# A change to a kernel

A Trainium2 kernel in Tile. Each change is traced through the code before it is run; then its result is given, and at the end why.

## The inputs

From the reference program:

~~~python
kernel_name = 'mk_flamingo_gated_d1_seqx_r4_5f5b74'
~~~

The reference program's inputs, by name, type and shape:

~~~text
x: float32 [4, 512, 512]
ctx_2048: float32 [4, 1024, 512]
g_xattn: float32 [1]
g_ffn: float32 [1]
L0_xattn_Wq: float32 [512, 512]
L0_xattn_bq: float32 [512]
L0_xattn_Wkv: float32 [512, 1024]
L0_xattn_bkv: float32 [1024]
L0_xattn_Wp: float32 [512, 512]
L0_xattn_bp: float32 [512]
L0_ffn_w1: float32 [2048, 512]
L0_ffn_b1: float32 [2048]
L0_ffn_ln_g: float32 [2048]
L0_ffn_ln_b: float32 [2048]
L0_ffn_w2: float32 [512, 2048]
L0_ffn_b2: float32 [512]
~~~

## The kernel

This version passes the check below.

~~~python
import math
from contextlib import ExitStack
import concourse.bass as bass
import concourse.tile as tile
from concourse import mybir
from concourse._compat import with_exitstack
from concourse.masks import make_identity
F32 = mybir.dt.float32
BF16 = mybir.dt.bfloat16
F16 = mybir.dt.float16
I16 = mybir.dt.int16
AF = mybir.ActivationFunctionType
ALU = mybir.AluOpType
AX = mybir.AxisListType
PSUM = bass.MemoryType.PSUM
DRAM = bass.MemoryType.DRAM
P = 128
EPS = 1e-5
MAGIC = 12582912.0
LN255 = math.log(255.0)
INT_STEP = 2.0**-24
@with_exitstack
def flamingo_kernel(
    ctx: ExitStack,
    tc: tile.TileContext,
    x: bass.AP,
    cond: bass.AP,
    g_xattn: bass.AP,
    g_ffn: bass.AP,
    wq: bass.AP,
    bq: bass.AP,
    wkv: bass.AP,
    bkv: bass.AP,
    wp: bass.AP,
    bp: bass.AP,
    w1: bass.AP,
    b1: bass.AP,
    ln_g: bass.AP,
    ln_b: bass.AP,
    w2: bass.AP,
    b2: bass.AP,
    out: bass.AP,
):
    nc = tc.nc
    x = x.flatten_outer_dims()
    cond = cond.flatten_outer_dims()
    out = out.flatten_outer_dims()
    NQ, C = x.shape
    NK = cond.shape[0]
    H, HD = 16, 32
    INNER = w1.shape[0]
    QT, KT, CC, IC = NQ // P, NK // P, C // P, INNER // P
    HPG = P // HD
    NG = H // HPG
    QSCALE = 1.0 / math.sqrt(HD)
    def row(v, width):
        return v.rearrange("(a w) -> a w", a=1).broadcast_to([P, width])
    keep = ctx.enter_context(tc.tile_pool(name="keep", bufs=1))
    dram = ctx.enter_context(tc.tile_pool(name="dram", bufs=1, space=DRAM))
    ident = keep.tile([P, P], F32, name="ident")
    make_identity(nc, ident)
    ident_b = keep.tile([P, P], BF16, name="ident_b")
    nc.vector.tensor_copy(ident_b, ident)
    ones = keep.tile([P, P], F32, name="ones")
    nc.vector.memset(ones, 1.0)
    fold = keep.tile([P, P], F32, name="fold")
    nc.vector.memset(fold, 0.0)
    for a in range(HPG):
        for b in range(HPG):
            r0 = a * HD
            nc.vector.tensor_copy(
                fold[r0 : r0 + HD, b * HD : (b + 1) * HD], ident[r0 : r0 + HD, r0 : r0 + HD]
            )
    eps = keep.tile([P, 1], F32, name="eps")
    nc.vector.memset(eps, EPS)
    tg1 = keep.tile([P, 1], F32, name="tg1")
    nc.sync.dma_start(tg1, row(g_xattn, 1))
    tg2 = keep.tile([P, 1], F32, name="tg2")
    nc.sync.dma_start(tg2, row(g_ffn, 1))
    nc.scalar.activation(tg1, tg1, AF.Tanh)
    nc.scalar.activation(tg2, tg2, AF.Tanh)
    sq = keep.tile([P, QT, H], F32, name="sq")
    nsq = keep.tile([P, QT, H], F32, name="nsq")
    sv = keep.tile([P, NG], F32, name="sv")
    rowsum = keep.tile([P, QT, H], F32, name="rowsum")
    W3 = 3 * C + HD
    q3d = dram.tile([NQ, W3], BF16, name="q3d")
    k3d = dram.tile([NK, W3], BF16, name="k3d")
    od = dram.tile([C, NQ], F32, name="od")
    def rstd_of(pool, var, scale=1.0):
        r = pool.tile([P, 1], F32, tag="rstd", name="rstd")
        nc.scalar.activation(r, var, AF.Sqrt, bias=eps, scale=scale)
        nc.vector.reciprocal(r, r)
        return r
    def stats_of(pool, t, n):
        st = pool.tile([P, n // 512, nc.vector.BN_STATS_DIM], F32, tag=f"st{n}", name="st")
        for i in range(n // 512):
            nc.vector.bn_stats(st[:, i, :], t[:, i * 512 : (i + 1) * 512])
        mv = pool.tile([P, nc.vector.BN_AGGR_DIM], F32, tag="mv", name="mv")
        nc.vector.bn_aggr(mv, st)
        return mv
    def round_to(dst, src):
        nc.vector.tensor_scalar(dst, src, MAGIC, MAGIC, ALU.add, ALU.subtract)
    with tc.tile_pool(name="ints", bufs=1) as ints:
        vq = ints.tile([P, KT, C], F16, name="vq")
        def integers(pool, f, scale):
            f3 = f.rearrange("p (h d) -> p h d", d=HD)
            amax = pool.tile([P, H], F32, tag="amax", name="amax")
            nc.vector.tensor_reduce(amax, f3, AX.X, ALU.max, apply_absolute_value=True)
            nc.vector.tensor_scalar(scale, amax, 1.0 / 127.0, 1e-8, ALU.mult, ALU.max)
            inv = pool.tile([P, H], F32, tag="inv", name="inv")
            nc.vector.reciprocal(inv, scale)
            nc.vector.tensor_tensor(f3, f3, inv.unsqueeze(2).to_broadcast([P, H, HD]), ALU.mult)
        def transposed(pool, t, psum):
            pt = psum.tile([P, CC, P], F32, tag="tr", name="tr")
            for c in range(CC):
                nc.tensor.transpose(pt[:, c, :], t[:, c * P : (c + 1) * P], ident)
            tT = pool.tile([P, CC, P], F32, tag="tT", name="tT")
            nc.scalar.copy(tT, pt)
            return tT
        def heads3(ap):
            return ap.rearrange("p (h d) -> p h d", d=HD)
        with tc.tile_pool(name="pw", bufs=1) as pw, tc.tile_pool(
            name="pp", bufs=2
        ) as pp, tc.tile_pool(name="pl", bufs=3) as pl, tc.tile_pool(
            name="ps", bufs=2, space=PSUM
        ) as ps:
            wq_sb = pw.tile([P, CC, C], F32, name="wq_sb")
            nc.sync.dma_start(wq_sb, wq.rearrange("(c p) n -> p c n", p=P))
            wkv_sb = pw.tile([P, CC, 2 * C], F32, name="wkv_sb")
            nc.scalar.dma_start(wkv_sb, wkv.rearrange("(c p) n -> p c n", p=P))
            bq_sb = pw.tile([P, C], F32, name="bq_sb")
            nc.scalar.dma_start(bq_sb, row(bq, C))
            bkv_sb = pw.tile([P, 2 * C], F32, name="bkv_sb")
            nc.scalar.dma_start(bkv_sb, row(bkv, 2 * C))
            nc.vector.tensor_scalar(bq_sb, bq_sb, QSCALE, None, ALU.mult)
            rows3 = [pw.tile([P, W3], BF16, name=f"rows3_{n}") for n in range(4)]
            for r3 in rows3:
                nc.gpsimd.memset(r3[:, 3 * C :], 0.0)
            def parts(r3):
                return r3[:, : 3 * C].rearrange("p (h n d) -> p h n d", n=3, d=HD)
            for t in range(QT):
                xt = pl.tile([P, C], F32, tag="in", name="xt")
                nc.sync.dma_start(xt, x[t * P : (t + 1) * P, :])
                mv = stats_of(pp, xt, C)
                r = rstd_of(pp, mv[:, 1:2])
                xn = pp.tile([P, C], F32, name="xn")
                nc.vector.tensor_scalar(xn, xt, mv[:, 0:1], r, ALU.subtract, ALU.mult)
                xT = transposed(pp, xn, ps)
                acc = ps.tile([P, C], F32, tag="mm", name="qacc")
                for c in range(CC):
                    nc.tensor.matmul(
                        acc, xT[:, c, :], wq_sb[:, c, :], start=(c == 0), stop=(c == CC - 1)
                    )
                qf = pp.tile([P, C], F32, tag="f", name="qf")
                nc.vector.scalar_tensor_tensor(qf, acc, QSCALE, bq_sb, ALU.mult, ALU.add)
                integers(pp, qf, sq[:, t, :])
                r3 = rows3[t % 4]
                r4 = parts(r3)
                round_to(r4[:, :, 0, :], heads3(qf))
                for n in (1, 2):
                    nc.gpsimd.tensor_copy(r4[:, :, n, :], r4[:, :, 0, :])
                nc.sync.dma_start(q3d[t * P : (t + 1) * P, :], r3)
            nc.vector.tensor_scalar(nsq, sq, -1.0, None, ALU.mult)
            vf = pw.tile([P, KT, C], F32, name="vf")
            VR = 8
            vm = pw.tile([P, C], F32, name="vm")
            for t in range(KT):
                ct = pl.tile([P, C], F32, tag="in", name="ct")
                nc.sync.dma_start(ct, cond[t * P : (t + 1) * P, :])
                cT = transposed(pp, ct, ps)
                kacc = ps.tile([P, C], F32, tag="mm", name="kacc")
                for c in range(CC):
                    nc.tensor.matmul(
                        kacc, cT[:, c, :], wkv_sb[:, c, :C], start=(c == 0), stop=(c == CC - 1)
                    )
                vacc = ps.tile([P, C], F32, tag="mm", name="vacc")
                for c in range(CC):
                    nc.tensor.matmul(
                        vacc, cT[:, c, :], wkv_sb[:, c, C:], start=(c == 0), stop=(c == CC - 1)
                    )
                kf = pp.tile([P, C], F32, tag="f", name="kf")
                nc.vector.tensor_tensor(kf, kacc, bkv_sb[:, :C], ALU.add)
                nc.vector.tensor_tensor(vf[:, t, :], vacc, bkv_sb[:, C:], ALU.add)
                sk = pp.tile([P, H], F32, name="sk")
                integers(pp, kf, sk)
                round_to(kf, kf)
                kf3 = heads3(kf)
                nc.vector.tensor_tensor(
                    kf3, kf3, sk.unsqueeze(2).to_broadcast([P, H, HD]), ALU.mult
                )
                r3 = rows3[t % 4]
                r4 = parts(r3)
                nc.scalar.copy(r4[:, :, 0, :], kf3)
                nc.vector.tensor_tensor(kf3, kf3, r4[:, :, 0, :], ALU.subtract)
                nc.scalar.copy(r4[:, :, 1, :], kf3)
                nc.gpsimd.tensor_tensor(r4[:, :, 2, :], kf3, r4[:, :, 1, :], ALU.subtract)
                nc.sync.dma_start(k3d[t * P : (t + 1) * P, :], r3)
                if t % VR == VR - 1:
                    a = t - (VR - 1)
                    vr = vm if t < VR else pp.tile([P, C], F32, tag="f", name="vr")
                    nc.vector.tensor_reduce(
                        vr,
                        vf[:, a : a + VR, :].rearrange("p t c -> p c t"),
                        AX.X,
                        ALU.max,
                        apply_absolute_value=True,
                    )
                    if t >= VR:
                        nc.vector.tensor_tensor(vm, vm, vr, ALU.max)
            vmT = ps.tile([P, CC, P], F32, tag="tr", name="vmT")
            for c in range(CC):
                nc.tensor.transpose(vmT[:, c, :], vm[:, c * P : (c + 1) * P], ident)
            nc.vector.tensor_reduce(sv, vmT, AX.X, ALU.max)
            nc.vector.tensor_scalar(sv, sv, 1.0 / 127.0, 1e-8, ALU.mult, ALU.max)
            isv = pw.tile([P, CC], F32, name="isv")
            nc.vector.reciprocal(isv, sv)
            isv_w = pp.tile([P, CC, P], F32, tag="tT", name="isv_w")
            nc.vector.tensor_copy(isv_w, isv.unsqueeze(2).to_broadcast([P, CC, P]))
            isv_p = ps.tile([P, CC, P], F32, tag="tr", name="isv_p")
            for c in range(CC):
                nc.tensor.transpose(isv_p[:, c, :], isv_w[:, c, :], ident)
            isv_b = pw.tile([P, C], F32, name="isv_b")
            nc.scalar.copy(isv_b, isv_p.rearrange("p c n -> p (c n)"))
            for t in range(0, KT, 4):
                part = vf[:, t : t + 4, :]
                eng = nc.vector if t % 8 else nc.gpsimd
                eng.tensor_tensor(
                    part, part, isv_b.unsqueeze(1).to_broadcast([P, 4, C]), ALU.mult
                )
                round_to(vq[:, t : t + 4, :], part)
            nc.vector.tensor_scalar(sv, sv, 1.0 / INT_STEP, None, ALU.mult)
        CHUNKS = ((0, 1536), (1536, 1536), (3072, 1024))
        TG = 2
        K3 = 3 * HD
        with tc.tile_pool(name="ah", bufs=2) as ah, tc.tile_pool(
            name="as", bufs=2
        ) as asb, tc.tile_pool(name="ar", bufs=3) as ar, tc.tile_pool(
            name="at", bufs=5
        ) as at, tc.tile_pool(name="asc", bufs=2, space=PSUM) as asc, tc.tile_pool(
            name="aav", bufs=1, space=PSUM
        ) as aav:
            steps = [(h, t) for h in range(H) for t in range(QT)]
            live = {}
            heads = {}
            todo = []
            def load_head(h):
                k3T = ah.tile([P, 1, NK], BF16, name="k3T")
                nc.sync.dma_start_transpose(k3T, k3d[:, h * K3 : h * K3 + P])
                q3T = ah.tile([P, 1, NQ], BF16, name="q3T")
                nc.sync.dma_start_transpose(q3T, q3d[:, h * K3 : h * K3 + P])
                heads[h] = (k3T, q3T)
            def scores(i, n):
                h, t = steps[i]
                k3T, q3T = heads[h]
                if n == 0:
                    live[i] = (
                        asb.tile([P, NK], F32, name="s"),
                        ar.tile([P, len(CHUNKS)], F32, name="m3"),
                    )
                s, m3 = live[i]
                k0, w = CHUNKS[n]
                ps_s = asc.tile([P, CHUNKS[0][1]], F32, name="ps_s")
                for b in range(w // 512):
                    nc.tensor.matmul(
                        ps_s[:, b * 512 : (b + 1) * 512],
                        q3T[:K3, 0, t * P : (t + 1) * P],
                        k3T[:K3, 0, k0 + b * 512 : k0 + (b + 1) * 512],
                        start=True,
                        stop=True,
                    )
                nc.vector.tensor_scalar(
                    s[:, k0 : k0 + w], ps_s[:, :w], 1.0, m3[:, n - 1 : n] if n else None,
                    ALU.mult, ALU.max, accum_out=m3[:, n : n + 1],
                )
            def exps(i):
                h, t = steps[i]
                s, m3 = live.pop(i)
                nb = ar.tile([P, 1], F32, name="nb")
                nc.gpsimd.tensor_scalar(
                    nb, m3[:, len(CHUNKS) - 1 :], nsq[:, t, h : h + 1], LN255, ALU.mult, ALU.add
                )
                r = ar.tile([P, NK], I16, name="r")
                nc.scalar.activation(
                    r, s, AF.Exp, bias=nb, scale=sq[:, t, h : h + 1], accum_out=rowsum[:, t, h : h + 1]
                )
                if t % TG == 0:
                    heads["r", h, t // TG] = at.tile([P, TG, KT, P], F16, name="rT")
                rT = heads["r", h, t // TG]
                nc.sync.dma_start_transpose(rT[:, t % TG, :, :], r.bitcast(F16))
                if t % TG == TG - 1:
                    todo.append((i + 4, h, t // TG))
            def values(h, tg):
                rT = heads.pop(("r", h, tg))
                g, j = divmod(h, HPG)
                acc = aav.tile([P, TG * P], F32, name="acc")
                for kb in range(KT):
                    c = kb % HPG
                    nc.tensor.matmul(
                        acc[c * HD : (c + 1) * HD, :],
                        vq[:, kb, h * HD : (h + 1) * HD],
                        rT[:, :, kb, :],
                        start=(kb < HPG),
                        stop=(kb >= KT - HPG),
                        tile_position=(0, c * HD),
                    )
                    if kb < KT - 1:
                        yield
                accs = ar.tile([P, TG * P], F32, name="accs", bufs=2)
                nc.scalar.copy(accs, acc)
                four = aav.tile([P, TG * P], F32, name="four")
                nc.tensor.matmul(four, fold, accs, start=True, stop=True)
                rows = slice(j * HD, (j + 1) * HD)
                o = ar.tile([P, TG * P], F32, name="o", bufs=2)
                nc.scalar.activation(o[rows, :], four[rows, :], AF.Copy, scale=sv[rows, g : g + 1])
                nc.scalar.dma_start(
                    od[h * HD : (h + 1) * HD, tg * TG * P : (tg + 1) * TG * P], o[rows, :]
                )
                yield
            load_head(0)
            running = None
            for i in range(len(steps) + 10):
                if i < len(steps) and steps[i][1] == QT // 2 and steps[i][0] + 1 < H:
                    load_head(steps[i][0] + 1)
                for n in range(len(CHUNKS)):
                    if i < len(steps):
                        scores(i, n)
                    if n == 0 and 1 <= i <= len(steps):
                        exps(i - 1)
                    for _ in range(6):
                        if running is None and todo and todo[0][0] <= i:
                            running = values(*todo.pop(0)[1:])
                        if running is not None and next(running, "end") == "end":
                            running = None
            while todo or running is not None:
                if running is None:
                    running = values(*todo.pop(0)[1:])
                for _ in running:
                    pass
                running = None
    fw = ctx.enter_context(tc.tile_pool(name="fw", bufs=1))
    wp_sb = fw.tile([P, CC, C], F32, name="wp_sb")
    nc.scalar.dma_start(wp_sb, wp.rearrange("(c p) n -> p c n", p=P))
    vecs = {}
    for name, v, n in (
        ("bp", bp, C),
        ("b1", b1, INNER),
        ("lg", ln_g, INNER),
        ("lb", ln_b, INNER),
        ("b2", b2, C),
    ):
        vecs[name] = fw.tile([P, n], F32, name=f"{name}_sb")
        nc.scalar.dma_start(vecs[name], row(v, n))
    w1T = fw.tile([P, CC, INNER], BF16, name="w1T")
    w2T = fw.tile([P, IC, C], BF16, name="w2T")
    ws = fw.tile([P, 2], F32, name="ws")
    xqT = fw.tile([P, CC, NQ], BF16, name="xqT")
    dq1 = fw.tile([P, QT], F32, name="dq1")
    ps = ctx.enter_context(tc.tile_pool(name="fps", bufs=2, space=PSUM))
    with tc.tile_pool(name="wr", bufs=1) as wr:
        raw = [wr.tile([P, C * IC], F32, name=f"raw{n}") for n in range(2)]
        nc.sync.dma_start(
            raw[0].rearrange("p (o c) -> p o c", c=C), w1.rearrange("(o p) c -> p o c", p=P)
        )
        nc.sync.dma_start(
            raw[1].rearrange("p (o c) -> p o c", c=INNER), w2.rearrange("(o p) c -> p o c", p=P)
        )
        part = wr.tile([P, 2], F32, name="part")
        for n in range(2):
            sums = wr.tile([P, IC], F32, tag="sums", name="sums")
            nc.vector.tensor_reduce(
                sums,
                raw[n].rearrange("p (o c) -> p o c", c=C),
                AX.X,
                ALU.add,
                apply_absolute_value=True,
            )
            nc.vector.tensor_reduce(part[:, n : n + 1], sums, AX.X, ALU.add)
        tot = ps.tile([P, 2], F32, tag="tr", name="tot")
        nc.tensor.matmul(tot, ones, part, start=True, stop=True)
        nc.vector.tensor_scalar(ws, tot, 1.0 / (C * INNER), 1e-5, ALU.mult, ALU.max)
        iws = wr.tile([P, 2], F32, name="iws")
        nc.vector.reciprocal(iws, ws)
        def ternary(n):
            nc.vector.tensor_scalar(raw[n], raw[n], iws[:, n : n + 1], 1.0, ALU.mult, ALU.min)
            nc.vector.tensor_scalar(raw[n], raw[n], -1.0, MAGIC, ALU.max, ALU.add)
            w = wr.tile([P, C * IC], BF16, tag="wi", name=f"wi{n}")
            nc.vector.tensor_scalar(w, raw[n], MAGIC, None, ALU.subtract)
            return w
        wi = ternary(0)
        for c in range(CC):
            for o8 in range(IC // 8):
                pt = ps.tile([P, 8, P], BF16, tag="trb", name="ptw1")
                for o in range(8):
                    at = (o8 * 8 + o) * C + c * P
                    nc.tensor.transpose(pt[:, o, :], wi[:, at : at + P], ident_b)
                nc.scalar.copy(
                    w1T[:, c, o8 * 8 * P : (o8 + 1) * 8 * P], pt.rearrange("p o n -> p (o n)")
                )
        wi = ternary(1)
        for i2 in range(IC // 2):
            pt = ps.tile([P, 2, CC, P], BF16, tag="trb", name="ptw2")
            for i in range(2):
                for o in range(CC):
                    at = o * INNER + (i2 * 2 + i) * P
                    nc.tensor.transpose(pt[:, i, o, :], wi[:, at : at + P], ident_b)
            nc.scalar.copy(
                w2T[:, i2 * 2 : i2 * 2 + 2, :], pt.rearrange("p i o n -> p i (o n)")
            )
    x1 = fw.tile([P, QT, C], F32, name="x1")
    def act_quant(pool, f, n, w, dq, dst):
        ss = pool.tile([P, 1], F32, tag="ss", name="ss")
        nc.scalar.activation(dst, f, AF.Square, accum_out=ss)
        r = rstd_of(pool, ss, 1.0 / n)
        a = pool.tile([P, 1], F32, tag="a", name="a")
        nc.vector.tensor_reduce(a, f, AX.X, ALU.max, apply_absolute_value=True)
        nc.vector.tensor_scalar(a, a, r, 1e-5, ALU.mult, ALU.max)
        sc = pool.tile([P, 1], F32, tag="sc", name="sc")
        nc.vector.reciprocal(sc, a)
        nc.vector.tensor_scalar(sc, sc, 127.0, r, ALU.mult, ALU.mult)
        nc.vector.tensor_scalar(dq, a, 1.0 / 127.0, ws[:, w : w + 1], ALU.mult, ALU.mult)
        nc.vector.tensor_scalar(f, f, sc, MAGIC, ALU.mult, ALU.add)
        nc.vector.tensor_scalar(dst, f, MAGIC, None, ALU.subtract)
    with tc.tile_pool(name="fa", bufs=2) as fa:
        for t in range(QT):
            tok = slice(t * P, (t + 1) * P)
            xt = fa.tile([P, C], F32, name="xt2")
            nc.sync.dma_start(xt, x[tok, :])
            step = fa.tile([P, H], F32, name="step")
            nc.vector.reciprocal(step, rowsum[:, t, :])
            step_w = fa.tile([P, H, HD], F32, name="step_w")
            nc.vector.tensor_copy(step_w, step.unsqueeze(2).to_broadcast([P, H, HD]))
            pst = ps.tile([P, NG, P], F32, tag="tr", name="pst")
            for g in range(NG):
                nc.tensor.transpose(
                    pst[:, g, :],
                    step_w[:, g * HPG : (g + 1) * HPG, :].rearrange("p h d -> p (h d)"),
                    ident,
                )
            o = fa.tile([P, NG, P], F32, name="o")
            nc.sync.dma_start(o, od[:, tok].rearrange("(g p) n -> p g n", p=P))
            nc.vector.tensor_tensor(o, pst, o, ALU.mult)
            py = ps.tile([P, C], F32, tag="mm", name="py")
            for g in range(NG):
                nc.tensor.matmul(
                    py, o[:, g, :], wp_sb[:, g, :], start=(g == 0), stop=(g == NG - 1)
                )
            y = fa.tile([P, C], F32, name="y")
            nc.vector.tensor_tensor(y, py, vecs["bp"], ALU.add)
            nc.vector.scalar_tensor_tensor(x1[:, t, :], y, tg1, xt, ALU.mult, ALU.add)
            mv = stats_of(fa, x1[:, t, :], C)
            r = rstd_of(fa, mv[:, 1:2])
            xn = fa.tile([P, C], F32, name="xn2")
            nc.vector.tensor_scalar(xn, x1[:, t, :], mv[:, 0:1], r, ALU.subtract, ALU.mult)
            xi = fa.tile([P, C], BF16, name="xi")
            act_quant(fa, xn, C, 0, dq1[:, t : t + 1], xi)
            pt = ps.tile([P, CC, P], BF16, tag="trb", name="ptx")
            for c in range(CC):
                nc.tensor.transpose(pt[:, c, :], xi[:, c * P : (c + 1) * P], ident_b)
            nc.scalar.copy(xqT[:, :, tok], pt)
    GT = 4
    with tc.tile_pool(name="fh", bufs=2) as fh, tc.tile_pool(name="fb", bufs=2) as fb:
        for g4 in range(QT // GT):
            shape = [P, GT, INNER]
            h4 = fh.tile(shape, F32, name="h4")
            hs = [h4[:, i, :] for i in range(GT)]
            for t, h in zip(range(g4 * GT, (g4 + 1) * GT), hs):
                tok = slice(t * P, (t + 1) * P)
                for n in range(INNER // 512):
                    cols = slice(n * 512, (n + 1) * 512)
                    ph = ps.tile([P, 512], F32, tag="mm", name="ph")
                    for c in range(CC):
                        nc.tensor.matmul(
                            ph, xqT[:, c, tok], w1T[:, c, cols], start=(c == 0), stop=(c == CC - 1)
                        )
                    nc.vector.scalar_tensor_tensor(
                        h[:, cols], ph, dq1[:, t : t + 1], vecs["b1"][:, cols], ALU.mult, ALU.add
                    )
            for h in hs:
                nc.scalar.activation(h, h, AF.Silu)
            for h in hs:
                nc.scalar.activation(h, h, AF.Gelu)
            for t, h in zip(range(g4 * GT, (g4 + 1) * GT), hs):
                mv = stats_of(fb, h, INNER)
                r = rstd_of(fb, mv[:, 1:2])
                nc.vector.scalar_tensor_tensor(
                    h, h, mv[:, 0:1], vecs["lg"], ALU.subtract, ALU.mult
                )
                nc.vector.scalar_tensor_tensor(h, h, r, vecs["lb"], ALU.mult, ALU.add)
                hi = fb.tile([P, INNER], BF16, name="hi")
                dq2 = fb.tile([P, 1], F32, name="dq2")
                act_quant(fb, h, INNER, 1, dq2, hi)
                hT = fb.tile([P, IC, P], BF16, name="hT")
                for i8 in range(IC // 8):
                    pt = ps.tile([P, 8, P], BF16, tag="trb", name="pth")
                    for i in range(8):
                        at = (i8 * 8 + i) * P
                        nc.tensor.transpose(pt[:, i, :], hi[:, at : at + P], ident_b)
                    nc.scalar.copy(hT[:, i8 * 8 : (i8 + 1) * 8, :], pt)
                py = ps.tile([P, C], F32, tag="tr", name="py2")
                for i in range(IC):
                    nc.tensor.matmul(
                        py, hT[:, i, :], w2T[:, i, :], start=(i == 0), stop=(i == IC - 1)
                    )
                y = fb.tile([P, C], F32, name="y2")
                nc.vector.scalar_tensor_tensor(y, py, dq2, vecs["b2"], ALU.mult, ALU.add)
                nc.vector.scalar_tensor_tensor(y, y, tg2, x1[:, t, :], ALU.mult, ALU.add)
                nc.sync.dma_start(out[t * P : (t + 1) * P, :], y)
_INS = [
    "x", "ctx_2048", "g_xattn", "g_ffn",
    "L0_xattn_Wq", "L0_xattn_bq", "L0_xattn_Wkv", "L0_xattn_bkv", "L0_xattn_Wp", "L0_xattn_bp",
    "L0_ffn_w1", "L0_ffn_b1", "L0_ffn_ln_g", "L0_ffn_ln_b", "L0_ffn_w2", "L0_ffn_b2",
]
_OUTS = [((4, 512, 512), "float32")]
def kernel(**inputs):
    import numpy as _np
    import concourse.bacc as _bacc
    import concourse.tile as _tile
    from concourse import mybir as _mybir
    from concourse.bass_utils import run_bass_kernel_spmd as _run
    nc = _bacc.Bacc("TRN2", target_bir_lowering=False, num_devices=1)
    arrays, args = {}, []
    for name in _INS:
        a = _np.ascontiguousarray(inputs[name])
        arrays[f"in_{name}_dram"] = a
        args.append(nc.dram_tensor(f"in_{name}_dram", a.shape, _mybir.dt.from_np(a.dtype), kind="ExternalInput").ap())
    for i, (shape, dtype) in enumerate(_OUTS):
        dt = _mybir.dt.from_np(_np.dtype(dtype))
        args.append(nc.dram_tensor(f"out_{i}_dram", shape, dt, kind="ExternalOutput").ap())
    with _tile.TileContext(nc) as tc:
        flamingo_kernel(tc, *args)
    r = _run(nc, [arrays], core_ids=[0])
    got = tuple(r.results[0][f"out_{i}_dram"] for i in range(len(_OUTS)))
    return got[0]
~~~

## The check

Each version is built for the chip and then run in the instruction-level simulator with its race detector on. The run must end, and the outputs must be finite and agree with the reference within bounds. A version can fail by a data race, a semaphore race, a deadlock, NaN or inf, wrong values, a read of memory that it has not written, or a refusal by the build. The simulator fills memory that was never written with NaN and refuses most reads of bytes that still belong to an earlier tile. Tile gives a tile its slot at its first write; tiles of one tag take their slots in the order in which the code first writes them, while other ready work may be reordered; a deadlock over slots is found when the kernel is built.

## Change 1, to the kernel above

~~~diff
--- before.py
+++ after.py
@@ -9,6 +9,7 @@
 BF16 = mybir.dt.bfloat16
 F16 = mybir.dt.float16
 I16 = mybir.dt.int16
+U8 = mybir.dt.uint8
 AF = mybir.ActivationFunctionType
 ALU = mybir.AluOpType
 AX = mybir.AxisListType
@@ -280,16 +281,37 @@
                 nc.gpsimd.tensor_scalar(
                     nb, m3[:, len(CHUNKS) - 1 :], nsq[:, t, h : h + 1], LN255, ALU.mult, ALU.add
                 )
-                r = ar.tile([P, NK], I16, name="r")
+                if t % 2 == 0:
+                    r = ar.tile([P, NK], I16, name="r", bufs=2)
+                    ints_out, patterns = r, r.bitcast(F16)
+                else:
+                    r = ar.tile([P, NK // 2, 2], U8, name="r8", bufs=1)
+                    ints_out = r.rearrange("p n two -> p two n")
+                    patterns = r.rearrange("p n two -> p (n two)").bitcast(I16)
                 nc.scalar.activation(
-                    r, s, AF.Exp, bias=nb, scale=sq[:, t, h : h + 1], accum_out=rowsum[:, t, h : h + 1]
+                    ints_out,
+                    s if t % 2 == 0 else s.rearrange("p (two n) -> p two n", two=2),
+                    AF.Exp,
+                    bias=nb,
+                    scale=sq[:, t, h : h + 1],
+                    accum_out=rowsum[:, t, h : h + 1],
                 )
                 if t % TG == 0:
                     heads["r", h, t // TG] = at.tile([P, TG, KT, P], F16, name="rT")
                 rT = heads["r", h, t // TG]
-                nc.sync.dma_start_transpose(rT[:, t % TG, :, :], r.bitcast(F16))
+                if t % 2 == 0:
+                    nc.sync.dma_start_transpose(rT[:, t % TG, :, :], patterns)
+                else:
+                    pT = at.tile([P, KT // 2, P], I16, name="pT", bufs=2)
+                    nc.sync.dma_start_transpose(pT, patterns)
+                    nc.gpsimd.tensor_copy(
+                        rT[:, t % TG, :, :].bitcast(I16).rearrange("p b q -> p (b q)"),
+                        pT.rearrange("p b q -> p (b q)")
+                        .bitcast(U8)
+                        .rearrange("p (n two) -> p two n", two=2),
+                    )
                 if t % TG == TG - 1:
-                    todo.append((i + 4, h, t // TG))
+                    todo.append((i + 5, h, t // TG))
             def values(h, tg):
                 rT = heads.pop(("r", h, tg))
                 g, j = divmod(h, HPG)
~~~

### Trace

1. The diff, hunk by hunk.
- Hunk 1 adds the name `U8`.
- Hunk 2a: for even `t`, `r` stays I16 [128, 4096] with `bufs=2` instead of the pool's 3. For odd `t`, a new tag `r8`, U8 [128, 2048, 2], `bufs=1`, is written through the view `p two n` and read as I16 [128, 2048].
- Hunk 2b: for odd `t` the Exp activation reads `s` as `p two n` and writes U8.
- Hunk 2c: for odd `t`, a new tag `pT`, I16 [128, 16, 128], `bufs=2`, in pool `at`, is filled by a transposing DMA on `nc.sync`. A GpSimd copy reads it as U8 and writes `rT[:, 1]` as I16.
- Hunk 2d: `values` starts at `i + 5` instead of `i + 4`.

2. Shapes. The output is (4, 512, 512), so NQ = 2048, QT = 16, C = 512. `CHUNKS` ends at 3072 + 1024, so NK = 4096 and KT = 32. The input name `ctx_2048` suggests 2048 keys. The passing code slices `s[:, k0 : k0 + w]` up to 4096 on `s` of [P, NK], so NK is 4096 after `flatten_outer_dims`. With TG = 2, odd `t` is exactly `t % TG == 1`.

3. Layout of the activation. Input element (two, n) is `s[p, two*2048 + n]`. Output element (two, n) is byte `2n + two` of `r8`. All 4096 bytes are written before `patterns` is read. Halfword n holds key n in its first byte and key 2048 + n in its second. Both access patterns keep the partition in dim 0, and the counts match at [128, 2, 2048]. The Trainium skill, "SBUF — State Buffer", states that a 1-byte dtype may start at any address, so the start at byte 1 is legal.

4. Does U8 hold the values? `nb = m * nsq + LN255` with `nsq = -sq`, so the argument is `sq*(s - m) + ln 255` and the result lies in (0, 255]. At s = m, fp32 cancellation and the Exp fit may give 255.00x. Under round-to-nearest that is 255; under truncation 254.99 gives 254 for I16 and U8 alike. Reaching 256 would need an error above 0.5, about 2e-3 relative. A product `sq*m` of size 100 has an fp32 rounding error near 1e-5, so there is no overflow. Whether the U8 conversion rounds as the I16 one does, the Trainium skill does not say. That remains the one numeric risk. `accum_out` is the same slice of `rowsum` in both branches.

5. Layout of the transpose. In the even branch a [128 q, 4096] source lands in `rT[:, 0]` of [128, 32, 128], and `values` uses `rT[:, :, kb, :]` against `vq[:, kb, ...]`. So destination [p, b, q] = source [q, b*128 + p]. The odd branch gives `pT[p, b, q]` = halfword `b*128 + p` of query q, for b in 0..15. The 16 × 128 = 2048 halfwords cover the source exactly, and every byte of `pT` is written.

6. Layout of the copy. `pT` flattened is [128, 2048] I16, or [128, 4096] U8. Viewed as `p two n`, n = b*128 + q. The destination is [128, 4096] I16, index `kb*128 + q`, and iteration order gives index `two*2048 + b*128 + q`, hence kb = 16*two + b.
- two = 0, b = 0: keys 0..127, block 0.
- two = 0, b = 15: keys 1920..2047, block 15.
- two = 1, b = 0: keys 2048..2175, block 16.
- two = 1, b = 15: keys 3968..4095, block 31.

The DMA moves halfwords whole, so the byte order cancels between write and read. U8 to I16 is exact for 0..255 and yields the same F16 subnormal bit patterns as the even branch, which `INT_STEP = 2**-24` undoes. The mapping is right.

7. Operand legality. The Trainium skill, "DMA: Bandwidth & Descriptors", lists for the transpose an HWDGE queue, an SBUF destination, a partition count that is a multiple of 16, and a 2-byte dtype with bf16 and fp16 in brackets. The DMA is on `nc.sync`, SBUF to SBUF, I16 on both sides, 128 partitions. I16 is 2 bytes wide but is not among the named types, and the even branch bitcasts to F16. Whether the builder tests width or name is not in the printed lines. The GpSimd copy has a 2-D output [128, 4096] and a 3-D input [128, 2, 2048]: the element counts are equal, the shapes are not, and the builder's rule is not printed either. Both operands are in SBUF, so the ban on GpSimd in PSUM is not touched. These two points stay open as possible refusals, neither shown.

8. Transpose streams. All transposes, `k3T`, `q3T`, `rT`, `pT`, are issued from `nc.sync`: one stream. The corruption described on the page cited in step 7 needs two streams.

9. SBUF per partition in the attention phase.
- `keep`: about 5 KiB.
- `vq`: 32 × 512 × 2 = 32 KiB.
- `ah`: (8 + 4) × 2 = 24 KiB.
- `s`: 16 × 2 = 32 KiB.
- `accs`, `o`: 4 KiB; `m3`, `nb` are small.
- `r`: 24 KiB before; now 16 + 4 for `r8` = 20 KiB.
- `rT`: 16 × 5 = 80 KiB; `pT`: 4 × 2 = 8 KiB.

Before about 201 KiB, now about 205 KiB, against about 208 usable, so bytes follow. `keep`: 512 + 256 + 512 + 512 + 3 × 1024 + four small tiles at 32 = 4992. Then 32768 + 24576 + 32768 + 4096 + 192 (six small slots) + 20480 + 81920 + 8192. The total is 209,984 bytes against about 212,800, leaving about 2,800 bytes. It fits. PSUM is unchanged.

10. Slots of `r`, `r8`, `pT`. `r8` of step 1 is freed by its DMA into `pT`, which needs a `pT` slot. `pT` of step 1 is freed by the GpSimd copy into `rT[:, 1]`, whose slot was taken at step 0's DMA. Step 3 reuses `r8` after DMA 1; step 5 reuses `pT` slot 0 after copy 1. Every release depends only on earlier-written instructions. In code order on GpSimd the copy of step i precedes `nb` of step i + 1, and ScalarE's Exp of step i + 1 waits on that `nb`. The copy needs only Exp i and its DMA, so this is at most a delay, not a cycle.

11. Slots of `rT` under the later start. `exps(1)` runs at loop trip 2 and queues group 0 for trip 6. A trip has 18 `next` calls; a group takes 32 yields plus one end call, 33 in all, under the 36 of two trips. Group g is allocated at trip 2g + 1, starts at trip 2g + 6 and finishes in trip 2g + 7. Group 5 needs group 0's slot at trip 11, and group 0 finished at trip 7. At most four groups are live in five slots. The last group, `exps(255)`, is due at trip 260 and done at 261, inside `range(266)`.

12. Ordering. `rT` now has a DMA writer and a GpSimd writer on disjoint halves, both issued before `values` reads. The bitcast views are access patterns of pool tiles, and Tile places the waits from Exp to DMA, DMA to copy, copy to matmul. No manual semaphore is added or removed.

13. Forecast. Layout, space, slots and ordering all close. What remains is possible, not certain: a refusal of the I16 transpose or the unequal shapes, then a rounding difference in U8. The riskiest new access is the GpSimd copy out of `pT`; its index map is closed by `.rearrange("p (n two) -> p two n", two=2)`, which undoes the interleave of `ints_out`. The version is expected to pass.

Verdict before the run: it passes the check (chance of passing: 62 in 100).

### Result

The version passed the check. It also gave the right result on a Trainium2 chip.

## Why change 1 passed

A near version produced NaN or inf:

~~~text
NonfiniteError: r8_1968 has 120 nan elements, 0.0457763671875%
~~~

From that version to this one:

~~~diff
--- before.py
+++ after.py
@@ -288,5 +288,5 @@
                     r = ar.tile([P, NK // 2, 2], U8, name="r8", bufs=1)
                     ints_out = r.rearrange("p n two -> p two n")
-                    patterns = r.rearrange("p n two -> p (n two)").bitcast(F16)
+                    patterns = r.rearrange("p n two -> p (n two)").bitcast(I16)
                 nc.scalar.activation(
                     ints_out,
@@ -303,5 +303,5 @@
                     nc.sync.dma_start_transpose(rT[:, t % TG, :, :], patterns)
                 else:
-                    pT = at.tile([P, KT // 2, P], F16, name="pT", bufs=2)
+                    pT = at.tile([P, KT // 2, P], I16, name="pT", bufs=2)
                     nc.sync.dma_start_transpose(pT, patterns)
                     nc.gpsimd.tensor_copy(
~~~

The fragile place is the dtype under which the packed bytes travel. Each halfword of `r8` holds key n and key 2048 + n, each 0..255. Read as F16, an upper byte of 124..127 or 252..255 sets all five exponent bits, which gives NaN when the mantissa is nonzero. Each row's maximum lands at or next to 255, and where its key is 2048 or above it is the upper byte, so such bytes occur. The message fits: 120 of 128 × 2048 = 262,144 halfwords is 0.0457763671875%. It names `r8_1968`, so the reader is likely the transposing DMA through `patterns`.

The rule comes from the message: the simulator rejects NaN in data that a transposing DMA reads through a float view. `.bitcast(I16)` on `patterns`, with `pT` declared I16, keeps the bytes integer on both sides of the DMA, and no cast arises. The even branch still uses `r.bitcast(F16)`. It is protected because I16 values 0..255 have a zero upper byte, so they are zero or subnormal.

The Trainium skill, "DMA: Bandwidth & Descriptors", names bf16 and fp16 as the 2-byte types for the transpose. I16 is not named there, yet this version built and was right on the chip. The F16 version on a chip: not run.

The trace in hindsight. Steps 3, 5 and 6 decided it by showing that the copy undoes the interleave. The sums recount: 209,984 bytes with about 2,800 spare, 33 calls a group, last group at trips 260 and 261.

The trace missed the nearest risk. Step 7 treated I16 only as a possible refusal and never asked what the packed bytes mean as F16.

Step 2 inferred NK = 4096, which the message's percentage confirms. Step 5 inferred the transpose layout from the passing code. Step 7 rested on unprinted builder rules. The result settles the open doubts: the I16 transpose and the unequal shapes build, and the U8 conversion stays within bounds.

To carry over. When a change packs two bytes into a halfword to pass through a 2-byte transpose, check which bit patterns the pair can form under the dtype of each view. An F16 view can read as NaN where an I16 view cannot.
